# A change to a kernel

A Trainium2 kernel in Tile for eight cores. Each change is traced through the code before it is run; then its result is given, and at the end why.

## The inputs

From the reference program:

~~~python
kernel_name = 'mk_seq_postln_d1_jaxref_r4_2717a1'
~~~

The reference program's inputs, by name, type and shape, before any split over the cores:

~~~text
L0_attn_x: bfloat16 [16, 1024, 256]
L0_attn_Wq: bfloat16 [256, 256]
L0_attn_bq: bfloat16 [256]
L0_attn_Wk: bfloat16 [256, 256]
L0_attn_bk: bfloat16 [256]
L0_attn_Wv: bfloat16 [256, 256]
L0_attn_bv: bfloat16 [256]
L0_attn_Wo: bfloat16 [256, 256]
L0_attn_bo: bfloat16 [256]
L0_ffn_W1: bfloat16 [1024, 256]
L0_ffn_b1: bfloat16 [1024]
L0_ffn_W2: bfloat16 [256, 1024]
L0_ffn_b2: bfloat16 [256]
~~~

## The kernel

This version passes the check below.

~~~python
import math
import numpy as np
import ml_dtypes
import concourse.bass as bass
from concourse import mybir
BF = mybir.dt.bfloat16
F32 = mybir.dt.float32
AF = mybir.ActivationFunctionType
OP = mybir.AluOpType
AX = mybir.AxisListType
PSUM = bass.MemoryType.PSUM
B, S, D, H, HD, DFF = 2, 1024, 256, 16, 16, 1024
EPS_LN = 1e-5
EPS_Q = 1e-5
ALPHA = 1.5
VW = 32
RATE = 0.78
WARM = 0.95
LIM = 100
def input_shard_spec():
    return {"L0_attn_x": (("core_a", "core_b", "hbm"), None, None)}
def _tables():
    inv = 1.0 / 10000.0 ** (np.arange(0, HD, 2, dtype=np.float32) / HD)
    fr = np.outer(np.arange(S, dtype=np.float32), inv.astype(np.float32))
    cos, sin = np.cos(fr), np.sin(fr)
    j = (np.arange(128) % HD) // 2
    sign = np.where(np.arange(128) % 2 == 0, -1.0, 1.0)
    ct = cos[:, j].T.astype(np.float32)
    st = (sin[:, j].T * sign[:, None]).astype(np.float32)
    tab = np.stack([ct.reshape(128, 2, 512), st.reshape(128, 2, 512)], axis=2)
    return np.ascontiguousarray(tab.reshape(128, 2048))
def _selectors():
    p = np.arange(128)
    r = p % 32
    sel = np.zeros((128, 8 + 128), np.float32)
    for par in range(2):
        own = (r // 16) == par
        slot = r == (16 if par == 0 else 0)
        sel[:, par * 4 + 0] = own
        sel[:, par * 4 + 1] = slot
        sel[:, par * 4 + 2] = ~slot
        sel[:, par * 4 + 3] = slot
        for i in range(128):
            if own[i]:
                sel[i, 8 + (i // 32) * 32 + (16 if par == 0 else 0)] = -ALPHA / 256.0
    return sel
def kernel(tc, ins, outs):
    nc = tc.nc
    x_d = ins["L0_attn_x"]
    out_d = outs[0]
    bf = ml_dtypes.bfloat16
    idm_np = np.zeros((128, 256), np.float32)
    idm_np[:, 0:128] = np.eye(128)
    idm_np[np.arange(128) ^ 1, 128 + np.arange(128)] = 1.0
    idm_d = nc.inline_tensor(idm_np.astype(bf), name="c_idm")
    tab_d = nc.inline_tensor(_tables(), name="c_tab")
    sel_d = nc.inline_tensor(_selectors(), name="c_sel")
    cols = [0.0]
    def width(ap):
        n = 1
        for d in ap.shape[1:]:
            n *= d
        return n
    def mm(out, lhsT, rhs, **kw):
        cols[0] += width(out) * lhsT.shape[0] / 128
        return nc.tensor.matmul(out, lhsT, rhs, **kw)
    def tp(out, in_, ident):
        cols[0] += width(out)
        return nc.tensor.transpose(out, in_, ident)
    import contextlib
    es = contextlib.ExitStack()
    with es:
        const = es.enter_context(tc.tile_pool(name="const", bufs=1))
        big = es.enter_context(tc.tile_pool(name="big", bufs=1))
        work = es.enter_context(tc.tile_pool(name="work", bufs=2))
        ptp = es.enter_context(tc.tile_pool(name="ptp", bufs=3))
        small = es.enter_context(tc.tile_pool(name="small", bufs=4))
        ps_s = es.enter_context(tc.tile_pool(name="ps_s", bufs=1, space=PSUM))
        ps_o = es.enter_context(tc.tile_pool(name="ps_o", bufs=1, space=PSUM))
        ps_m = es.enter_context(tc.tile_pool(name="ps_m", bufs=2, space=PSUM))
        idm = const.tile([128, 2, 128], BF, name="idm")
        nc.scalar.dma_start(out=idm[:], in_=idm_d[:, :].rearrange("p (r e) -> p r e", r=2))
        ident, swap = idm[:, 0, :], idm[:, 1, :]
        wT = {nm: const.tile([128, 2, D], BF, name=f"wT_{nm}") for nm in ("q", "k", "v", "o")}
        xs = [[big.tile([128, 4, D], BF, name=f"xs{b}{n}") for n in range(2)] for b in range(B)]
        xT = [[big.tile([128, 2, 512], BF, name=f"xT{b}{n}") for n in range(2)] for b in range(B)]
        w1T = const.tile([128, 2, DFF], BF, name="w1T")
        w2T = const.tile([128, 8, D], BF, name="w2T")
        ffw = work.tile([128, 4, 2048], BF, name="ev", bufs=1)
        def load_w(nm):
            nc.sync.dma_start_transpose(out=wT[nm][:], in_=ins[f"L0_attn_W{nm}"][:, :])
        def load_x(b, n):
            nc.sync.dma_start_transpose(out=xT[b][n][:], in_=x_d[b, n * 512:(n + 1) * 512, :])
        tab = [const.tile([128, 2, 512], F32, name=f"tab{n}") for n in range(2)]
        bcol = const.tile([128, 3, 2], BF, name="bcol")
        sel = const.tile([128, 8 + 128], F32, name="sel")
        tab_v = tab_d[:, :].rearrange("p (n r s) -> p n r s", n=2, r=2)
        load_x(0, 0)
        load_w("k")
        load_w("q")
        nc.scalar.dma_start(out=sel[:], in_=sel_d[:, :])
        for hf in range(2):
            nc.scalar.dma_start(out=tab[0][:, :, hf * 256:(hf + 1) * 256], in_=tab_v[:, 0, :, hf * 256:(hf + 1) * 256])
        for i, nm in ((0, "q"), (1, "k")):
            nc.gpsimd.dma_start(out=bcol[:, i, :], in_=ins[f"L0_attn_b{nm}"][:].rearrange("(m p) -> p m", p=128))
        load_w("v")
        load_x(0, 1)
        nc.sync.dma_start(out=tab[1][:], in_=tab_v[:, 1])
        load_w("o")
        nc.sync.dma_start_transpose(out=ffw[:, 0, :].rearrange("p (c f) -> p c f", c=2), in_=ins["L0_ffn_W1"][:, :])
        nc.sync.dma_start_transpose(out=ffw[:, 1, :].rearrange("p (f d) -> p f d", f=8), in_=ins["L0_ffn_W2"][:, :])
        for n in range(2):
            load_x(1, n)
        for b in range(B):
            for n in range(2):
                nc.sync.dma_start(out=xs[b][n][:], in_=x_d[b, n * 512:(n + 1) * 512, :].rearrange("(t p) d -> p t d", p=128))
        zeros = work.tile([128, 512], BF, name="rope0")
        nc.vector.memset(zeros[:], 0.0)
        warm = const.tile([128, 1], F32, name="warm")
        nc.vector.memset(warm[:], 0.0)
        nc.scalar.preload_act_table_set("natural_log_exp_and_others")
        nc.scalar.activation(out=warm[:], in_=warm[:], func=AF.Exp)
        epsln = const.tile([128, 1], F32, name="epsln")
        nc.vector.memset(epsln[:], EPS_LN)
        ones_row = const.tile([1, 128], BF, name="ones_row")
        nc.gpsimd.memset(ones_row[:], 1.0)
        ones_sq = const.tile([128, 128], F32, name="ones_sq")
        nc.gpsimd.memset(ones_sq[:], 1.0)
        mhalf = const.tile([128, 2], F32, name="mhalf")
        nc.gpsimd.memset(mhalf[:], -0.5)
        V, kT, qT = [], [], []
        for b in range(B):
            v_ = [big.tile([128, 2, H, VW], BF, name=f"V{b}{t}") for t in range(4)]
            for t in v_:
                nc.gpsimd.memset(t[:, :, :, HD + 1:VW], 0.0)
                nc.gpsimd.memset(t[:, :, :, HD:HD + 1], 1.0)
            V.append(v_)
            kT.append([[big.tile([128, 512], BF, name=f"kT{b}{g}{n}") for n in range(2)] for g in range(4)])
            qT.append([[big.tile([128, 512], BF, name=f"qT{b}{g}{n}") for n in range(2)] for g in range(4)])
        nc.gpsimd.dma_start(out=bcol[:, 2, :], in_=ins["L0_attn_bv"][:].rearrange("(m p) -> p m", p=128))
        b1c = const.tile([128, 8], BF, name="b1c")
        nc.gpsimd.dma_start(out=b1c[:], in_=ins["L0_ffn_b1"][:].rearrange("(m p) -> p m", p=128))
        rows = const.tile([1, 2, D], BF, name="rows")
        nc.gpsimd.dma_start(out=rows[:, 0, :], in_=ins["L0_attn_bo"][:].rearrange("(o d) -> o d", o=1))
        nc.gpsimd.dma_start(out=rows[:, 1, :], in_=ins["L0_ffn_b2"][:].rearrange("(o d) -> o d", o=1))
        def msb():
            return ps_m.tile([128, 512], F32, name="ms")
        def msbf(shape):
            return ps_m.tile(shape, BF, name="ms")
        def scratch(dt=F32):
            k = turn[0] = (turn[0] + 1) % 4
            if k % 2:
                return ps_m.tile([128, 512 if dt is F32 else 1024], dt, name="ms")[:, 0:512]
            return ps_s.tile([128, 3 - k // 2, 512 if dt is F32 else 1024], dt, name=f"sc{k // 2}")[:, 0, 0:512]
        def scratch_sc(dt):
            turn[0] = 1 if turn[0] in (0, 3) else 3
            return scratch(dt)
        turn = [3]
        def heat(n, src=None):
            ps = ps_o.tile([128, 512], F32, name="acc")
            for _ in range(n):
                mm(ps[:], zeros[:, 0:128] if src is None else ident, zeros[:] if src is None else src, start=True, stop=True)
        bias2 = const.tile([128, 2, 2, 2], F32, name="bias2")
        def prep_bias():
            ps = msb()
            for r in range(2):
                mm(ps[:, r * 4:r * 4 + 4], idm[:, r, :], bcol[:, 0:2, :].rearrange("p i m -> p (i m)"), start=True, stop=True)
            nc.vector.tensor_copy(out=bias2[:].rearrange("p i r m -> p r i m"), in_=ps[:, 0:8].rearrange("p (r i m) -> p r i m", r=2, i=2))
        bvb = const.tile([128, 2, 128], BF, name="bvb")
        bo_bc = const.tile([128, D], F32, name="bo_bc")
        b2_bc = const.tile([128, D], F32, name="b2_bc")
        def prep_rows():
            for c in range(2):
                nc.gpsimd.tensor_copy(out=bvb[:, c, :], in_=bcol[:, 2, c:c + 1].to_broadcast([128, 128]))
            yield -2
            ps = msb()
            for c in range(2):
                mm(ps[:, 0:D], bvb[:, c, :], wT["o"][:, c, :], start=(c == 0), stop=False)
            mm(ps[:, 0:D], ones_row[:], rows[:, 0, :], start=False, stop=True)
            nc.vector.tensor_copy(out=bo_bc[:], in_=ps[:, 0:D])
            yield 1
            ps = msb()
            mm(ps[:, 0:D], ones_row[:], rows[:, 1, :], start=True, stop=True)
            nc.vector.tensor_copy(out=b2_bc[:], in_=ps[:, 0:D])
            yield 1
        comp = {}
        def stat(nm, m, r, c):
            return (wR if r else wT)[nm][:, c, m * 128:(m + 1) * 128]
        wR = {nm: const.tile([128, 2, D], BF, name=f"wR_{nm}") for nm in ("q", "k")}
        def prep_rot(nm, m, copy):
            dst, src = [t[:].rearrange("p c (m e t) -> p c m e t", m=2, t=2)[:, :, m] for t in (wR[nm], wT[nm])]
            for t in range(2):
                copy(out=dst[:, :, :, t], in_=src[:, :, :, 1 - t])
        def proj(b, nm, m, n, early=False):
            i = 0 if nm == "q" else 1
            cp = work.tile([128, 512], BF, name=f"cp_{nm}{m}{n}", bufs=1)
            comp[(b, nm, m, n)] = cp
            ab = []
            for r in range(2):
                ps = scratch() if early is True else msb()[:]
                for c in range(2):
                    mm(ps, stat(nm, m, r, c), xT[b][n][:, c, :], start=(c == 0), stop=(c == 1))
                t = work.tile([128, 512], F32, name=f"rope{r}")
                nc.vector.scalar_tensor_tensor(out=t[:], in0=ps, scalar=bias2[:, i, r, m:m + 1], in1=tab[n][:, r, :], op0=OP.add, op1=OP.mult)
                ab.append(t)
                if r == 0:
                    yield 1
            eng = nc.vector if early and nm == "q" else nc.gpsimd
            eng.tensor_tensor(out=cp[:], in0=ab[0][:], in1=ab[1][:], op=OP.add)
            yield 1
        def k_split(b, m, par, n, eng=None):
            (eng or nc.gpsimd).tensor_scalar(out=kT[b][m * 2 + par][n][:], in0=comp[(b, "k", m, n)][:], scalar1=sel[:, par * 4:par * 4 + 1], scalar2=sel[:, par * 4 + 1:par * 4 + 2], op0=OP.mult, op1=OP.add)
        wsel = {}
        def wsel_piece(b, m, early=False):
            ks = small.tile([128, 1], F32, name="ks")
            if early:
                junk = work.tile([128, 256], BF, name="aq1", bufs=1)
                nc.scalar.activation(out=junk[:], in_=comp[(b, "k", m, 0)][:, 0:256], func=AF.Abs, accum_out=ks[:])
            else:
                nc.vector.tensor_reduce(out=ks[:], in_=comp[(b, "k", m, 0)][:, 0:256], axis=AX.X, op=OP.add, apply_absolute_value=True)
            w = work.tile([128, 128], BF, name=f"wsel{m}", bufs=1)
            nc.vector.tensor_scalar(out=w[:], in0=sel[:, 8:136], scalar1=ks[:], scalar2=None, op0=OP.mult)
            wsel[(b, m)] = w
        absq = {}
        def abs_piece(b, m, n, early=False):
            aq = work.tile([128, 512], BF, name=f"aq{n}", bufs=1)
            cq = comp[(b, "q", m, n)]
            if early:
                nc.scalar.activation(out=aq[:], in_=cq[:], func=AF.Abs)
            else:
                nc.vector.tensor_scalar(out=aq[:].bitcast(mybir.dt.int16), in0=cq[:].bitcast(mybir.dt.int16), scalar1=0x7FFF, scalar2=None, op0=OP.bitwise_and)
            absq[(b, m, n)] = aq
        def q_split(b, m, n, pars=(0, 1)):
            ps = msb()[:]
            mm(ps, wsel[(b, m)][:], absq[(b, m, n)][:], start=True, stop=True)
            for par in pars:
                nc.vector.scalar_tensor_tensor(out=qT[b][m * 2 + par][n][:], in0=ps, scalar=sel[:, par * 4 + 3:par * 4 + 4], in1=comp[(b, "q", m, n)][:], op0=OP.mult, op1=OP.add)
        def v_piece(b, t2):
            ps = msb()
            for u in range(2):
                t = t2 * 2 + u
                for c in range(2):
                    mm(ps[:, u * D:(u + 1) * D], xT[b][t // 4][:, c, (t % 4) * 128:(t % 4 + 1) * 128], wT["v"][:, c, :], start=(c == 0), stop=(c == 1))
            nc.vector.tensor_copy(out=V[b][t2][:, :, :, 0:HD], in_=ps[:].rearrange("p (u h d) -> p u h d", u=2, d=HD))
        def quant(src, n, nm):
            s = small.tile([128, 2], F32, name="gs")
            flat = ffw[:, src, :]
            for hf in range(2):
                nc.vector.tensor_reduce(out=s[:, hf:hf + 1], in_=flat[:, hf * 1024:(hf + 1) * 1024], axis=AX.X, op=OP.add, apply_absolute_value=True)
                yield -1 - 2 * hf
            ps = msb()
            mm(ps[:, 0:2], ones_sq[:], s[:], start=True, stop=True)
            th = const.tile([128, 4], F32, name=f"th_{nm}")
            nc.vector.tensor_reduce(out=th[:, 2:3], in_=ps[:, 0:2], axis=AX.X, op=OP.add)
            nc.vector.tensor_scalar(out=th[:, 0:1], in0=th[:, 2:3], scalar1=0.5 / n, scalar2=0.5 * EPS_Q, op0=OP.mult, op1=OP.add)
            nc.vector.tensor_scalar(out=th[:, 1:2], in0=th[:, 0:1], scalar1=-1.0, scalar2=None, op0=OP.mult)
            yield -1
            neg = ffw[:, 2, :]
            qf = w2T[:].rearrange("p f d -> p (f d)") if src else w1T[:].rearrange("p c f -> p (c f)")
            nc.vector.tensor_scalar(out=neg, in0=flat, scalar1=th[:, 1:2], scalar2=None, op0=OP.is_lt)
            yield -1
            nc.vector.tensor_scalar(out=qf, in0=flat, scalar1=th[:, 0:1], scalar2=None, op0=OP.is_gt)
            yield -1
            nc.gpsimd.tensor_tensor(out=qf, in0=qf, in1=neg, op=OP.subtract)
            yield -1
        def late_prep():
            yield from prep_rows()
            yield from quant(0, 1024.0 * 256.0, "w1")
            yield from quant(1, 1024.0 * 256.0, "w2")
        chunks = [(0, 0, 512), (0, 512, 512), (1, 0, 256), (1, 256, 256), (1, 512, 128), (1, 640, 128), (1, 768, 128), (1, 896, 128)]
        steps, ends = [], []
        flow = []
        for ci, (b, q0, nq) in enumerate(chunks):
            flow += [(ci, g, kc, j) for g in range(4) for kc in range(8 * nq // 512) for j in range(4)]
            ends.append(len(flow))
        while sum(map(len, steps)) < len(flow):
            at = sum(map(len, steps))
            steps.append(flow[at:at + (2 if len(steps) % 2 else 3)])
        nsteps = len(steps)
        ends = [next(i for i in range(nsteps) if sum(map(len, steps[:i + 1])) >= e) for e in ends]
        rden = const.tile([128, B * S // 128 * H], F32, name="rden")
        rbase = [sum(c[2] for c in chunks[:ci]) // 128 * H for ci in range(len(chunks))]
        o_t, pts, acc = {}, {}, {}
        def scores(i, us=None):
            us = steps[i] if us is None else us
            ps = ps_s.tile([128, 3 - i % 2, 512], F32, name=f"sc{i % 2}")
            for kk in range(4):
                for a, (ci, g, kc, j) in enumerate(us):
                    b, q0, nq = chunks[ci]
                    kpu = 512 // nq
                    if kk >= kpu:
                        continue
                    kt = kc * kpu + kk
                    r = slice(32 * j, 32 * j + 32)
                    mm(
                        ps[:, a, kk * nq:(kk + 1) * nq], kT[b][g][kt // 4][r, (kt % 4) * 128:(kt % 4 + 1) * 128],
                        qT[b][g][q0 // 512][r, q0 % 512:q0 % 512 + nq], start=True, stop=True)
            pt = ptp.tile([128, 3 - i % 2, 512], BF, name=f"pt{i % 2}")
            nc.scalar.activation(out=pt[:, 0:len(us), :], in_=ps[:, 0:len(us), :], func=AF.Exp, scale=0.25)
            for a, u in enumerate(us):
                pts[u] = pt[:, a, :]
        def pv(u):
            ci, g, kc, j = u
            b, q0, nq = chunks[ci]
            kpu, nqt = 512 // nq, nq // 128
            pt = pts.pop(u)
            if kc == 0 and j == 0:
                acc[(ci, g)] = (ps_o.tile([128, nqt, 4, VW], F32, name="acc"), [])
            a, st = acc[(ci, g)]
            h = (g // 2) * 8 + 2 * j + g % 2
            for kk in range(kpu):
                kt = kc * kpu + kk
                for qt in range(nqt):
                    is_st = kt == 0 and j == 0 and qt == 0
                    col = kk * nq + qt * 128
                    ins_ = mm(
                        a[:, qt, j, :], pt[:, col:col + 128], V[b][kt // 2][:, kt % 2, h, :],
                        start=is_st, stop=(kt == 7 and j == 3 and qt == nqt - 1), skip_group_check=True)
                    if is_st:
                        st.append(ins_)
                    elif kt == 0:
                        tc.add_manual_dep(ins_.ins, st[0].ins.name, mybir.DependencyInfo(mybir.DependencyClass.NoSync, mybir.DependencyReason.DATA), reason="bank start")
            if kt == 7 and j == 3:
                if g == 0:
                    o_t[ci] = work.tile([128, nqt, D], BF, name="o_t")
                r0 = rbase[ci] + g * 4 * nqt
                r = rden[:, r0:r0 + 4 * nqt].rearrange("p (a c) -> p a c", c=4)
                nc.vector.reciprocal(out=r, in_=a[:, :, :, HD])
                ov = o_t[ci][:].rearrange("p q (m j e d) -> p q m j e d", m=2, j=4, e=2)[:, :, g // 2, :, g % 2, :]
                nc.vector.tensor_tensor(out=ov, in0=a[:, :, :, 0:HD], in1=r.unsqueeze(3).to_broadcast([128, nqt, 4, HD]), op=OP.mult)
        def rstd_of(mv, n):
            r = small.tile([128, 2], F32, name="rstd", bufs=4)
            nc.gpsimd.tensor_scalar(out=r[:, 0:n], in0=mv[:, 0:n, 1], scalar1=EPS_LN, scalar2=None, op0=OP.add)
            nc.gpsimd.tensor_tensor(out=r[:, 0:n], in0=r[:, 0:n], in1=mhalf[:, 0:n], op=OP.pow)
            return r
        def tail(ci):
            b, q0, nq = chunks[ci]
            nqt = nq // 128
            lag = 1 if nq == 128 else 2
            pairs = [list(range(a, min(a + 2, nqt))) for a in range(0, nqt, 2)]
            o = o_t[ci]
            x_ = xs[b][q0 // 512]
            xb = work.tile([128, nqt, D], F32, name=f"xb{ci % 2}", bufs=1)
            for qt in range(nqt):
                nc.gpsimd.tensor_tensor(out=xb[:, qt, :], in0=x_[:, q0 % 512 // 128 + qt, :], in1=bo_bc[:], op=OP.add)
            def transposed(src, nm):
                ps = msbf([128, 2, nq])
                for qt in range(nqt):
                    for c in range(2):
                        tp(ps[:, c, qt * 128:(qt + 1) * 128], src[:, qt, c * 128:(c + 1) * 128], ident)
                t = work.tile([128, 2, nq], BF, name=nm)
                nc.vector.tensor_copy(out=t[:], in_=ps[:])
                return t
            def norm(qts, t, mv, r, dst):
                for u, qt in enumerate(qts):
                    nc.vector.tensor_scalar(out=dst[:, qt, :], in0=t[:, u, :], scalar1=mv[:, u, 0:1], scalar2=r[:, u:u + 1], op0=OP.subtract, op1=OP.mult)
            def stats(ps, res, qts):
                n = len(qts)
                t = work.tile([128, 2, D], F32, name=f"t1{ci % 2}")
                nc.vector.tensor_tensor(out=t[:, 0:n, :], in0=ps[:, 0:n * D].rearrange("p (u d) -> p u d", u=n), in1=res[:, qts[0]:qts[0] + n, :], op=OP.add)
                mv = small.tile([128, 2, 2], F32, name="mv", bufs=4)
                for u in range(n):
                    bs = small.tile([128, 6], F32, name="bs")
                    nc.vector.bn_stats(out=bs[:], in_=t[:, u, :])
                    nc.vector.bn_aggr(out=mv[:, u, :], in_=bs[:])
                return t, mv, rstd_of(mv, n)
            oT = transposed(o, "oT")
            yield lag
            x1 = work.tile([128, nqt, D], BF, name="x1")
            xr = work.tile([128, nqt, D], F32, name=f"xb{ci % 2}", bufs=1)
            pend = []
            for qts in pairs:
                ps = msb()
                for u, qt in enumerate(qts):
                    for c in range(2):
                        mm(ps[:, u * D:(u + 1) * D], oT[:, c, qt * 128:(qt + 1) * 128], wT["o"][:, c, :], start=(c == 0), stop=(c == 1))
                pend.append((qts,) + stats(ps, xb, qts))
                yield 1 + (qts is pairs[-1])
            for qts, t, mv, r in pend:
                norm(qts, t, mv, r, x1)
                for qt in qts:
                    nc.gpsimd.tensor_tensor(out=xr[:, qt, :], in0=x1[:, qt, :], in1=b2_bc[:], op=OP.add)
                yield -lag if qts is pairs[-1] else -1
            x1T = transposed(x1, "x1T")
            yield lag
            hT = work.tile([128, 8, nq], BF, name=f"hT{ci % 2}", bufs=1)
            fpb = 512 // nq
            for f0 in range(0, 8, fpb):
                ps = msb()
                for f in range(f0, f0 + fpb):
                    o_ = (f - f0) * nq
                    for c in range(2):
                        mm(ps[:, o_:o_ + nq], w1T[:, c, f * 128:(f + 1) * 128], x1T[:, c, :], start=(c == 0), stop=(c == 1))
                for f in range(f0, f0 + fpb):
                    o_ = (f - f0) * nq
                    nc.vector.tensor_scalar(out=hT[:, f, :], in0=ps[:, o_:o_ + nq], scalar1=b1c[:, f:f + 1], scalar2=0.0, op0=OP.add, op1=OP.max)
                yield 1 + f0 // (8 - fpb)
            ob = work.tile([128, nqt, D], BF, name="ob")
            pend = []
            for qts in pairs:
                ps = msb()
                n = 0
                for u, qt in enumerate(qts):
                    for f in range(8):
                        mm(ps[:, u * D:(u + 1) * D], hT[:, f, qt * 128:(qt + 1) * 128], w2T[:, f, :], start=(f == 0), stop=(f == 7))
                        n += 1
                        if n % 4 == 0 and n < 8 * len(qts):
                            yield 1
                pend.append((qts,) + stats(ps, xr, qts))
                yield 1 + (qts is pairs[-1])
            for qts, t, mv, r in pend:
                norm(qts, t, mv, r, ob)
            if ci == len(chunks) - 2:
                held.append(ob)
            else:
                send(ci, ob)
            yield -1
        held = []
        def last_tail(ci):
            b, q0, nq = chunks[ci]
            n, c0 = q0 // 512, q0 % 512
            ps1 = msb()[:, 0:D]
            for c in range(2):
                mm(ps1, bvb[:, c, :], wT["o"][:, c, :], start=(c == 0), stop=False, skip_group_check=True)
            mm(ps1, ones_row[:], rows[:, 0, :], start=False, stop=False, skip_group_check=True)
            for c in range(2):
                mm(ps1[:, c * 128:(c + 1) * 128], xT[b][n][:, c, c0:c0 + 128], ident, start=False, stop=False, skip_group_check=True)
            yield 0
            def transposed(src, nm):
                ps = scratch_sc(BF)
                for c in range(2):
                    tp(ps[:, c * 128:(c + 1) * 128], src[:, 0, c * 128:(c + 1) * 128], ident)
                t = work.tile([128, 2, 128], BF, name=nm)
                nc.vector.tensor_copy(out=t[:].rearrange("p c q -> p (c q)"), in_=ps[:, 0:256])
                return t
            def stats(ps):
                bs = small.tile([128, 6], F32, name="bs")
                nc.vector.bn_stats(out=bs[:], in_=ps)
                mv = small.tile([128, 2], F32, name="mv", bufs=4)
                nc.vector.bn_aggr(out=mv[:], in_=bs[:])
                r = small.tile([128, 2], F32, name="rstd", bufs=4)
                nc.scalar.activation(out=r[:, 0:1], in_=mv[:, 1:2], func=AF.Ln, bias=epsln[:])
                nc.scalar.activation(out=r[:, 1:2], in_=r[:, 0:1], func=AF.Exp, scale=-0.5)
                return mv, r
            def norm(ps, mr, dst):
                nc.vector.tensor_scalar(out=dst, in0=ps, scalar1=mr[0][:, 0:1], scalar2=mr[1][:, 1:2], op0=OP.subtract, op1=OP.mult)
            oT = transposed(o_t[ci], "oT")
            for c in range(2):
                mm(ps1, oT[:, c, :], wT["o"][:, c, :], start=False, stop=(c == 1), skip_group_check=True)
            check(1, rbase[-2], B * S // 128 * H)
            bad = work.tile([128, 32], BF, name="wsel1", bufs=1)
            ball = work.tile([128, 8, 32], BF, name="wsel0", bufs=1)
            nc.vector.tensor_scalar(out=bad[:], in0=okay[:, 1:2].to_broadcast([128, 32]), scalar1=okay[:, 0:1], scalar2=0.5, op0=OP.mult, op1=OP.is_lt)
            x1 = work.tile([128, 1, D], BF, name="x1")
            mr = stats(ps1)
            yield 1
            norm(ps1, mr, x1[:, 0, :])
            while not held:
                more()
            send(ci - 1, held[0], (bad, ball))
            heat(1, w1T[:, 0, 0:512])
            x1T = transposed(x1, "x1T")
            yield 0
            hT = work.tile([128, 8, nq], BF, name=f"hT{ci % 2}", bufs=1)
            for k in range(4):
                ps = scratch()
                for u in range(2):
                    f = k * 2 + u
                    for c in range(2):
                        mm(ps[:, u * 128:(u + 1) * 128], w1T[:, c, f * 128:(f + 1) * 128], x1T[:, c, :], start=(c == 0), stop=(c == 1))
                for u in range(2):
                    f = k * 2 + u
                    if k % 2:
                        nc.scalar.activation(out=hT[:, f, :], in_=ps[:, u * 128:(u + 1) * 128], func=AF.Relu, bias=b1c[:, f:f + 1])
                    else:
                        nc.vector.tensor_scalar(out=hT[:, f, :], in0=ps[:, u * 128:(u + 1) * 128], scalar1=b1c[:, f:f + 1], scalar2=0.0, op0=OP.add, op1=OP.max)
            ob = work.tile([128, 1, D], BF, name="ob")
            bank = ps_o.tile([128, 512], F32, name="acc")
            ps2 = bank[:, 0:D]
            mm(ps2, ones_row[:], rows[:, 1, :], start=True, stop=False, skip_group_check=True)
            for c in range(2):
                mm(ps2[:, c * 128:(c + 1) * 128], x1T[:, c, :], ident, start=False, stop=False, skip_group_check=True)
            for f in range(8):
                mm(ps2, hT[:, f, :], w2T[:, f, :], start=False, stop=(f == 7), skip_group_check=True)
            mr = stats(ps2)
            worst = small.tile([128, 1], F32, name="ks")
            nc.vector.tensor_reduce(out=worst[:], in_=ball[:], axis=AX.XY, op=OP.max)
            norm(ps2, mr, ob[:, 0, :])
            ps = scratch_sc(F32)
            mm(ps[:, 0:1], ones_sq[:], worst[:], start=True, stop=True)
            nc.vector.tensor_scalar(out=flag[:], in0=ps[:, 0:1], scalar1=0.5, scalar2=None, op0=OP.is_ge)
            send(ci, ob)
        def send(ci, ob, extra=None):
            b, q0, nq = chunks[ci]
            nqt = nq // 128
            ev = work.tile([128, 8, nqt, D], BF, name="ev" if nq > 128 else "evs", bufs=1 if nq > 128 else 2)
            outs_ = [ev[:]] + ([extra[1][:]] if extra else [])
            with tc.collective(replica_groups=[list(range(8))], shared_outs=outs_, sems=1) as cc:
                (recv,) = cc.sems
                cc.remote_dma_broadcast_einops(ev[:].rearrange("p r t d -> p r (t d)"), ob[:].rearrange("p t d -> p (t d)"), remote_sem=recv, repeat="R p f -> S p R f")
                if extra:
                    cc.remote_dma_broadcast_einops(extra[1][:], extra[0][:], remote_sem=recv, repeat="R p f -> S p R f")
                cc.wait_inc(recv, 16 * len(outs_), acquire=outs_)
            dst = out_d[:, :, :].rearrange("(r b) s d -> b r s d", b=2)[b][:, q0:q0 + nq, :].rearrange("r (t p) d -> p r t d", p=128)
            last = ci == len(chunks) - 1
            if nqt == 1:
                for hf in range(2):
                    (nc.scalar if last and hf else nc.sync).dma_start(out=dst[:, hf * 4:(hf + 1) * 4, 0, :], in_=ev[:, hf * 4:(hf + 1) * 4, 0, :])
            else:
                for r in range(8):
                    nc.sync.dma_start(out=dst[:, r], in_=ev[:, r, :, :])
        def drain(gen):
            for _ in gen:
                pass
        es.enter_context(tc.manual_schedule(engines={mybir.EngineType.PE, mybir.EngineType.Activation, mybir.EngineType.DVE}))
        heat(8)
        prep_bias()
        prep_rot("k", 0, nc.vector.tensor_copy)
        prep_rot("q", 0, nc.scalar.copy)
        for nm in ("k", "q"):
            prep_rot(nm, 1, nc.gpsimd.tensor_copy)
        def rope_part(nm, lo, hi, banks):
            i = 0 if nm == "q" else 1
            if (0, nm, 0, 0) not in comp:
                comp[(0, nm, 0, 0)] = work.tile([128, 512], BF, name=f"cp_{nm}00", bufs=1)
            ab = []
            for r in range(2):
                ps = banks()[:, 0:hi - lo]
                for c in range(2):
                    mm(ps, stat(nm, 0, r, c), xT[0][0][:, c, lo:hi], start=(c == 0), stop=(c == 1))
                t = work.tile([128, 512], F32, name=f"rope{r}")
                nc.vector.scalar_tensor_tensor(out=t[:, 0:hi - lo], in0=ps, scalar=bias2[:, i, r, 0:1], in1=tab[0][:, r, lo:hi], op0=OP.add, op1=OP.mult)
                ab.append(t[:, 0:hi - lo])
            nc.vector.tensor_tensor(out=comp[(0, nm, 0, 0)][:, lo:hi], in0=ab[0], in1=ab[1], op=OP.add)
        def k_part(lo, hi):
            nc.scalar.activation(out=kT[0][0][0][:, lo:hi], in_=comp[(0, "k", 0, 0)][:, lo:hi], func=AF.Identity, scale=sel[:, 0:1], bias=sel[:, 1:2])
        def shift_part(lo, hi):
            ps = scratch()[:, 0:hi - lo]
            mm(ps, wsel[(0, 0)][:], absq[(0, 0, 0)][:, lo:hi], start=True, stop=True)
            nc.vector.scalar_tensor_tensor(out=qT[0][0][0][:, lo:hi], in0=ps, scalar=sel[:, 3:4], in1=comp[(0, "q", 0, 0)][:, lo:hi], op0=OP.mult, op1=OP.add)
        absq[(0, 0, 0)] = work.tile([128, 512], BF, name="aq0", bufs=1)
        def abs_part(lo, hi):
            nc.scalar.activation(out=absq[(0, 0, 0)][:, lo:hi], in_=comp[(0, "q", 0, 0)][:, lo:hi], func=AF.Abs)
        rope_part("k", 0, 256, scratch)
        heat(1)
        rope_part("q", 0, 256, scratch)
        heat(1)
        wsel_piece(0, 0, early=True)
        abs_part(0, 256)
        rope_part("q", 256, 512, scratch)
        heat(2)
        shift_part(0, 256)
        k_part(0, 256)
        abs_part(256, 512)
        heat(2)
        shift_part(256, 512)
        spare = [ps_s.tile([128, 2, 512], F32, name="sc1")[:, 0, :], msb()]
        rope_part("k", 256, 512, lambda: spare.pop(0))
        def rest0():
            b = 0
            k_part(256, 512)
            v_piece(b, 0)
            yield 1
            yield from proj(b, "k", 0, 1, early=2)
            v_piece(b, 1)
            yield 1
            k_split(b, 0, 0, 1, nc.vector)
            v_piece(b, 2)
            yield 1
            k_split(b, 0, 1, 0)
            q_split(b, 0, 0, pars=(1,))
            k_split(b, 0, 1, 1)
            yield 1
            v_piece(b, 3)
            yield 1
            yield from proj(b, "k", 1, 0)
            yield from proj(b, "q", 1, 0)
            wsel_piece(b, 1)
            yield from proj(b, "k", 1, 1)
            abs_piece(b, 1, 0)
            k_split(b, 1, 0, 0)
            k_split(b, 1, 1, 0)
            yield 2
            q_split(b, 1, 0)
            k_split(b, 1, 0, 1)
            k_split(b, 1, 1, 1)
            yield 1
            yield from proj(b, "q", 0, 1)
            yield from proj(b, "q", 1, 1)
            abs_piece(b, 0, 1)
            yield 1
            q_split(b, 0, 1)
            abs_piece(b, 1, 1)
            yield 1
            q_split(b, 1, 1)
            yield 1
        def batch(b):
            for m in range(2):
                yield from proj(b, "k", m, 0)
                yield from proj(b, "k", m, 1)
                wsel_piece(b, m)
                yield from proj(b, "q", m, 0)
                k_split(b, m, 0, 0)
                k_split(b, m, 1, 0)
                yield from proj(b, "q", m, 1)
                k_split(b, m, 0, 1)
                k_split(b, m, 1, 1)
                abs_piece(b, m, 0)
                if m == 0:
                    for t2 in range(2):
                        v_piece(b, t2)
                        yield 1
                abs_piece(b, m, 1)
                if m == 0:
                    for t2 in range(2):
                        v_piece(b, t2 + 2)
                        yield 1
                else:
                    yield 2
                for n in range(2):
                    q_split(b, m, n)
                    yield 2
        okay = const.tile([128, 2], F32, name="okay")
        flag = const.tile([128, 1], mybir.dt.int32, name="flag")
        def check(part, lo, hi):
            a = work.tile([128, B * S // 128 * H], F32, name="cp_k00", bufs=1)
            nc.vector.tensor_scalar(out=a[:, lo:hi], in0=rden[:, lo:hi], scalar1=2.0 ** -LIM, scalar2=None, op0=OP.is_ge)
            nc.vector.scalar_tensor_tensor(out=a[:, lo:hi], in0=rden[:, lo:hi], scalar=2.0 ** LIM, in1=a[:, lo:hi], op0=OP.is_le, op1=OP.mult)
            nc.vector.tensor_reduce(out=okay[:, part:part + 1], in_=a[:, lo:hi], axis=AX.X, op=OP.min)
        def guard_early():
            check(0, 0, rbase[-2])
            yield 1
        def exact_shift(b, m, par, n):
            g = m * 2 + par
            mask = sel[:, par * 4 + 2:par * 4 + 3]
            slot = 16 if par == 0 else 0
            qz = work.tile([128, 512], BF, name="cp_q00", bufs=1)
            nc.vector.tensor_scalar(out=qz[:], in0=qT[b][g][n][:], scalar1=mask, scalar2=None, op0=OP.mult)
            mx = work.tile([128, 4, 4], F32, name="cp_q01", bufs=1)
            for qt in range(4):
                for j in range(4):
                    ps = ps_s.tile([128, 2, 512], F32, name="sc1")
                    r = slice(32 * j, 32 * j + 32)
                    for kn in range(2):
                        mm(ps[:, kn, :], qz[r, qt * 128:(qt + 1) * 128], kT[b][g][kn][r, :], start=True, stop=True)
                    nc.vector.tensor_reduce(out=mx[:, qt, j:j + 1], in_=ps[:], axis=AX.XY, op=OP.max)
            spread = work.tile([128, 4, 4, 32], BF, name="cp_k01", bufs=1)
            nc.vector.memset(spread[:], 0.0)
            nc.vector.tensor_scalar(out=spread[:, :, :, slot], in0=mx[:], scalar1=-1.0, scalar2=None, op0=OP.mult)
            ps = msbf([128, 512])
            for qt in range(4):
                tp(ps[:, qt * 128:(qt + 1) * 128], spread[:, qt, :, :].rearrange("p j r -> p (j r)"), ident)
            nc.vector.scalar_tensor_tensor(out=qT[b][g][n][:], in0=qT[b][g][n][:], scalar=mask, in1=ps[:], op0=OP.mult, op1=OP.add)
        def replay():
            for b in range(B):
                for m in range(2):
                    for par in range(2):
                        for n in range(2):
                            exact_shift(b, m, par, n)
            acc.clear()
            for ci in range(len(chunks)):
                us = [u for u in flow if u[0] == ci]
                for i in range(0, len(us), 2):
                    scores(1, us[i:i + 2])
                    for u in us[i:i + 2]:
                        pv(u)
                drain(tail(ci))
        todo = [(0, rest0), (0, late_prep), (0, lambda: batch(1))]
        todo += [(ends[c] + (3 if chunks[c][2] > 128 else 2), lambda c=c: tail(c)) for c in range(len(chunks) - 1)]
        todo.insert(-1, (ends[-3] + 6, guard_early))
        active = []
        credit, need = [0.0], [0.0]
        ctab = xT[0][0][:, 0, :]
        def fill(i):
            while len(active) < 2 and todo and todo[0][0] <= i:
                active.append([todo.pop(0)[1](), 0])
            credit[0] = min(credit[0] + (1.0 if i < 24 or i >= ends[2] else RATE), 2.0)
            if credit[0] < 1.0:
                return
            for ent in list(active):
                if ent[1] > i:
                    continue
                try:
                    lag = next(ent[0])
                    ent[1] = i + abs(lag)
                    if lag < 0:
                        if i >= ends[-2]:
                            continue
                        return
                    credit[0] -= 1.0
                    return
                except StopIteration:
                    active.remove(ent)
        def idle(i):
            need[0] = max(need[0] + (904 if i % 2 else 1331) * WARM - cols[0], -600.0)
            cols[0] = 0.0
            n = int(need[0] / 448 + 0.5) if need[0] > (600 if i % 2 else 200) else 0
            need[0] -= n * 448
            for _ in range(n):
                nc.tensor.matmul(msb()[:, 0:448], ident, ctab[:, 0:448], start=True, stop=True)
        queue, done = [], []
        scores(0)
        for i in range(nsteps):
            if i + 1 < nsteps:
                scores(i + 1)
            if i > 0:
                queue += [(i - 1, u) for u in steps[i - 1]]
                while queue:
                    at, u = queue[0]
                    if u[2] == 0 and u[3] == 0 and i < at + 3 and any(v[1] != u[1] or v[0] != u[0] for _, v in done[-1:]):
                        break
                    queue.pop(0)
                    done.append((at, u))
                    pv(u)
            if i < nsteps - 1:
                fill(i)
            idle(i)
        def more():
            while todo or active:
                if not active:
                    active.append([todo.pop(0)[1](), 0])
                try:
                    next(active[0][0])
                    return
                except StopIteration:
                    active.pop(0)
            heat(1, w1T[:, 0, 0:512])
        end = last_tail(len(chunks) - 1)
        next(end)
        for u in [u for _, u in queue] + steps[-1]:
            pv(u)
        while True:
            try:
                for _ in range(next(end)):
                    more()
            except StopIteration:
                break
        with tc.If(nc.values_load(flag[0:1, 0:1], min_val=0, max_val=1) > 0):
            replay()
~~~

## The check

Each version is built for the chip and then run in the instruction-level simulator with its race detector on. The run must end, and the outputs must be finite and agree with the reference within bounds. A version can fail by a data race, a semaphore race, a deadlock, NaN or inf, wrong values, a read of memory that it has not written, or a refusal by the build. The simulator fills memory that was never written with NaN and refuses most reads of bytes that still belong to an earlier tile. Tile gives a tile its slot at its first write; tiles of one tag take their slots in the order in which the code first writes them, while other ready work may be reordered; a deadlock over slots is found when the kernel is built.

## Change 1, to the kernel above

~~~diff
--- before.py
+++ after.py
@@ -16,6 +16,8 @@
 VW = 32
 RATE = 0.78
 WARM = 0.95
+MARGIN = 100
+FORCE = 2.5
 LIM = 100
 def input_shard_spec():
     return {"L0_attn_x": (("core_a", "core_b", "hbm"), None, None)}
@@ -55,17 +57,20 @@
     idm_d = nc.inline_tensor(idm_np.astype(bf), name="c_idm")
     tab_d = nc.inline_tensor(_tables(), name="c_tab")
     sel_d = nc.inline_tensor(_selectors(), name="c_sel")
-    cols = [0.0]
+    cols, spent, late = [0.0], [0.0], [0.0]
     def width(ap):
         n = 1
         for d in ap.shape[1:]:
             n *= d
         return n
     def mm(out, lhsT, rhs, **kw):
-        cols[0] += width(out) * lhsT.shape[0] / 128
+        w = width(out)
+        cols[0] += w * lhsT.shape[0] / 128
+        spent[0] += (0 if lhsT.shape[0] == 32 else 27 if w <= 32 else max(w / 1.95, 105))
         return nc.tensor.matmul(out, lhsT, rhs, **kw)
     def tp(out, in_, ident):
         cols[0] += width(out)
+        spent[0] += width(out) / 1.95
         return nc.tensor.transpose(out, in_, ident)
     import contextlib
     es = contextlib.ExitStack()
@@ -674,8 +679,9 @@
         def fill(i):
             while len(active) < 2 and todo and todo[0][0] <= i:
                 active.append([todo.pop(0)[1](), 0])
-            credit[0] = min(credit[0] + (1.0 if i < 24 or i >= ends[2] else RATE), 2.0)
-            if credit[0] < 1.0:
+            credit[0] = min(credit[0] + (1.0 if i < 24 or i >= ends[2] else RATE), 3.0)
+            room = (1331 if i % 2 else 904) - 372 - MARGIN
+            if credit[0] < 1.0 or (i >= 24 and credit[0] < FORCE and late[0] + 372 + spent[0] + 530 - (904 if i % 2 else 1331) > room):
                 return
             for ent in list(active):
                 if ent[1] > i:
@@ -699,6 +705,7 @@
             for _ in range(n):
                 nc.tensor.matmul(msb()[:, 0:448], ident, ctab[:, 0:448], start=True, stop=True)
         queue, done = [], []
+        spent[0] = 0.0
         scores(0)
         for i in range(nsteps):
             if i + 1 < nsteps:
@@ -715,6 +722,8 @@
             if i < nsteps - 1:
                 fill(i)
             idle(i)
+            late[0] = max(late[0] + 372 + spent[0] - (904 if i % 2 else 1331), 0.0)
+            spent[0] = 0.0
         def more():
             while todo or active:
                 if not active:
~~~

### Trace

**Step 1. The diff, hunk by hunk.**
- Constants `MARGIN = 100` and `FORCE = 2.5` are added.
- `cols, spent, late` become three one-element lists. `mm` adds a time estimate to `spent[0]`, and so does `tp`. The emitted instructions keep their operands.
- `fill`: the credit cap rises from 2.0 to 3.0. From step 24 a piece is also held back while `credit[0] < FORCE` and the estimate exceeds `room`.
- `spent[0] = 0.0` is set before `scores(0)`.
- Each trip ends with an update of `late[0]` and a reset of `spent[0]`.

No tile, bank, semaphore, tag, shape or index is edited. What moves is the step at which each filler piece is issued, and with it the order on PE, ACT and DVE under `manual_schedule`.

**Step 2. Names and build-time arithmetic.** `spent` and `late` are defined before `mm`, `tp` and `fill`, and are mutated through index 0, so the closures are legal. `w` is local to `mm`, and `room` is set before use in `fill`. `max(w / 1.95, 105)` takes Python numbers, since `width` multiplies shape entries. `replay` calls `mm` later and only adds to a counter. No new operand reaches an engine.

**Step 3. Step numbers.** A 512 chunk has 4·8·4 = 128 units, a 256 chunk 64, a 128 chunk 32, in all 512. Steps alternate 3 and 2 units, so two steps take 5. That gives `nsteps` = 205 and `ends` = 50, 102, 127, 153, 166, 178, 191, 204.

**Step 4. Can the gate starve filler for good?** Suppose the estimate always exceeds `room`. Credit still grows each trip, and at 2.5 the second operand of the `and` is false, so a piece runs. At rate 0.78 from 1.78: 2.56 runs and leaves 1.56; then 2.34 is held; then 3.0 (capped from 3.12) runs; 2.78 runs; 2.56 runs; and so on. The long-run rate remains about RATE. From `ends[2]` the rate is 1.0: 3.0 runs, leaves 2.0, and the next trip is 3.0 again, so the gate no longer binds once credit is full. The cost is a delay of a few trips, bounded by `FORCE`. A negative lag spends no credit, so a forced trip is followed by another.

**Step 5. Trips 0 to 23.** The gate is off (`i >= 24`). `rest0` has 22 yields, one of them `yield 2`. It gives its yields at steps 0 to 13 and 15 to 22 and ends at 23. Credit there is 1 per step; the higher cap allows no second piece in a trip because `fill` returns after one. Thus kT[0], qT[0] and V[0] come in the same order as before.

**Step 6. Is batch 1 written before it is read?** `scores(102)` holds unit 256, the first of batch 1, and is issued in trip 101 before `fill(101)`. So the m = 0 half must be issued by `fill(100)`, and the m = 1 half by about step 114 (unit 288, step 115). `late_prep` needs two further credits at most and 12 negative trips; `batch(1)` has 14 + 11 = 25 yields. From 24 to 100 are 77 trips, about 60 credits. Even with the gate always refusing below 2.5, and with twelve trips taken by negative pieces, the 25 pieces end near step 75. `batch` precedes `tail(0)` in `active`, so the tail takes only its lag trips. Slack is over twenty trips: no unwritten read of kT, qT or V.

**Step 7. Do w1T, w2T and the `ev` slot come in order?** `ffw` holds the single `ev` slot until `quant` ends. `tail(0)` enters `active` only from step 53 and only once `late_prep` or `batch` has left. `late_prep` stands first and needs about 16 trips plus lags, against 25 credits for `batch`; it leaves first, near 40. So the quantised weights and the last `ffw` read precede `send(0)`.

**Step 8. Can `o_t` (two slots) deadlock?** Chunk c+2 writes its tile after its g = 0 units, and `tail(c)` must have issued `transposed(o, ...)` by then.
- o_t[2] is written near step 109, while tail 0 runs from 53 to about 90.
- o_t[3] near 135; tail 1 starts at 105.
- o_t[4] near 158; tail 2 starts near 133.
- o_t[6] near 183; tail 4 starts at 168.
- o_t[7] near 196; tail 5 reads near 182.

A delay of two or three trips fits in each.

**Step 9. Can two open `ms` tiles block a third?** `tail` holds `ps = msb()` over `yield 1` in its w2T loop, and `idle` calls `msb()` between. With one open tile, the other slot serves `idle`. Two open would need both active generators in that loop. The first has lag 1 there, so on the next trip it is eligible and goes before the second; a gated trip runs neither. For tails 3 and 4 the second advances in lags of the first: the trips near 168 and 173, which issue closed pieces. The gate stops both alike, so no double opening arises.

**Step 10. `okay[:, 0:1]`.** `bad` reads it after the loop, before any `more()`, so `guard_early` must run in the loop. Tail 4 leaves near 184, guard enters near 185 behind tail 5 and runs in its first lag. A shift of two or three trips leaves over ten before 203.

**Step 11. The end.** Tail 6 starts at 193. `ps1` holds one `ms` slot from `next(end)`. If tail 6 is mid-pair, it holds the other; the single `more()` before `norm(ps1, ...)` closes it without a third allocation, and `scratch_sc` uses the `sc` tags. If tail 6 is earlier, that `more()` opens at most one. `while not held: more()` then completes it. Sends remain ordered: tail 5 finishes first, tail 6 is held, then the last.

**Step 12. Single-buffer tags.** `xb{ci % 2}` and `hT{ci % 2}` are shared by tails two apart; with two generators active in list order, tail c must leave before tail c+2 enters. `cp_*` of batch 0 are last read in `rest0`, done by 23. Cross-engine waits are generated by Tile from the new order.

**Step 13. Weighing.** No fault was found. The riskiest access is the read of kT[1] and qT[1] by `scores(102)`; it is closed by `credit[0] < FORCE`, which forces filler out at the old average rate. The forecast is a pass; residual doubt lies in slot interplay near the end.

Verdict before the run: it passes the check (chance of passing: 88 in 100).

### Result

The version passed the check.

## Why change 1 passed

A near version read memory that it had not written, or went out of bounds:

~~~text
concourse.bass_interp.WorkerFailure: Worker process crashed during simulation: 1 (exit code 1), 2 (exit code 1), 3 (exit code 1), 4 (exit code 1), 5 (exit code 1), 6 (exit code 1), 7 (exit code 1), 8 (exit code 1)
Worker 1 raised RuntimeError: Attempt to read data for sbuf tensor V00_173 (id: 32) accessed memory that's partially uninitialized
(The other workers' errors are in this exception's `raised`, and on stderr.)
~~~

From that version to this one:

~~~diff
--- before.py
+++ after.py
@@ -682,5 +682,5 @@
             credit[0] = min(credit[0] + (1.0 if i < 24 or i >= ends[2] else RATE), 3.0)
             room = (1331 if i % 2 else 904) - 372 - MARGIN
-            if credit[0] < 1.0 or (credit[0] < FORCE and late[0] + 372 + spent[0] + 530 - (904 if i % 2 else 1331) > room):
+            if credit[0] < 1.0 or (i >= 24 and credit[0] < FORCE and late[0] + 372 + spent[0] + 530 - (904 if i % 2 else 1331) > room):
                 return
             for ent in list(active):
@@ -706,4 +706,5 @@
                 nc.tensor.matmul(msb()[:, 0:448], ident, ctab[:, 0:448], start=True, stop=True)
         queue, done = [], []
+        spent[0] = 0.0
         scores(0)
         for i in range(nsteps):
~~~

The tight place is the start of `rest0`, where nothing may slip by one trip. Trip 1 calls `pv` for `steps[0]` before `fill(1)`. Those matmuls read `V[0][0]`, whose `0:HD` columns are written only by `v_piece(b, 0)`, the first piece of `rest0`. So `fill(0)` must issue it. `V[0][1]` is as tight: issued by `fill(3)`, read in trip 4.

The condition `i >= 24 and credit[0] < FORCE` keeps this right: before step 24 the new gate cannot refuse, and credit grows by 1.0 each trip.

The near version lacked that guard and `spent[0] = 0.0`. The prologue stayed in `spent`; `heat(8)` alone adds about 2100. At `fill(0)` the estimate was at least 372 + 2100 + 530 - 1331 = 1671 against a room of 432, with credit 1.0. The piece was held.

The message names `V00_173`, "partially uninitialized". That fits: the gpsimd memsets had written columns `HD` to `VW`, `v_piece` nothing. Only `pv` reads `V`, and it is first called in trip 1, so the first such read is a `pv` matmul of that trip. With the reset alone the estimate at `fill(0)` would be -429, so that trip would not be held (not run).

The rule comes from the code's issue order and the message.

On a chip. No chip run of this version is shown, and a pass in the simulator leaves that open.

The trace in hindsight. The forecast was right, and step 5 decided it: "The gate is off (`i >= 24`)". It did not check how tight those trips are, nor what the reset of `spent` removes.

Step 13 is false in "The riskiest access is the read of kT[1] and qT[1]". Step 6 itself gives that read over twenty trips of slack and step 10 gives `okay[:, 0:1]` only over ten, while `V[0][0]`, which the guarded gate cannot delay, has none. The term it leans on, `credit[0] < FORCE`, was true at `fill(0)` in the near version and, with the estimate above `room`, held the piece there.

Step 8's "tail 2 starts near 133" is an estimate: `ends[2] + 3`, which is 130, is the first trip at which tail 2 may enter `active`, and while tail 1 is still active it goes first.

The pass settles the doubt over slots near the end for the simulated build and run.

To carry over. When a gate may delay filler pieces that the code order places just before their readers, check the first trips for pieces with no slack, and what the gate's counter already holds when the loop starts.
